# A change to a kernel

A Trainium2 kernel in raw Bass. Each change is traced through the code before it is run; then its result is given, and at the end why.

## The inputs

From the reference program:

~~~python
kernel_name = 'mk_xattn_ffn_d1_seqx_r8_9e84fe'
~~~

The reference program's inputs, by name, type and shape:

~~~text
x: float32 [4, 256, 256]
ctx_1024: float32 [4, 256, 128]
L0_xattn_Wq: float32 [256, 2048]
L0_xattn_Wk: float32 [128, 2048]
L0_xattn_Wv: float32 [128, 2048]
L0_xattn_Wo: float32 [2048, 256]
L0_xattn_gq: float32 [128]
L0_xattn_gk: float32 [128]
L0_ffn_W_fc: float32 [1024, 256]
L0_ffn_W_proj: float32 [256, 1024]
~~~

## The kernel

This version passes the check below. Parts that the changes do not touch are left out, as marked.

~~~python
import math
import concourse.bass as bass
from concourse import mybir
from contextlib import ExitStack
def xattn_ffn(nc, x, ctx, Wq, Wk, Wv, Wo, gq, gk, W_fc, W_proj, out):
    f32 = mybir.dt.float32
    f32r = mybir.dt.float32r
    bf16 = mybir.dt.bfloat16
    ALU = mybir.AluOpType
    ACT = mybir.ActivationFunctionType
    AX = mybir.AxisListType
    P = 128
    B, SQ, DIM = x.shape
    SKV, CD = ctx.shape[1:]
    D = gq.shape[0]
    H = Wq.shape[1] // D
    HID = W_fc.shape[0]
    GROUP = 64
    NT = B * SQ // P
    KC = DIM // P
    HT = HID // P
    HALF = B * SQ // 2
    QT = SQ // P
    KT = SKV // P
    T4 = HALF // P
    PAIRS = H // 2
    STEPS = B * PAIRS
    UT = 2 * KT
    NG = 2 * KC * HID // GROUP
    CHUNKS = 16
    CG = NG // CHUNKS
    EPS = 1e-5
    EPS_F = 2.0 ** -23
    CLIP = 1.00117176771164e-08
# ... lines 35 to 39 left out
    with es:
        def sb(name, shape, dt=f32):
            return es.enter_context(nc.sbuf_tensor(name, shape, dt))
        def sem(name):
            return es.enter_context(nc.semaphore(name))
        xt = sb("xt", [P, NT, DIM])
        ct = sb("ct", [P, NT, CD])
        Wqr = [sb(f"Wqr{i}", [P, KC, 2 * D]) for i in range(2)]
# ... lines 48 to 102 left out
        def kept(place, n):
            part = place[:, n * KC * 2 * D:(n + 1) * KC * 2 * D]
            return part.rearrange("p (c n) -> p c n", c=KC)
# ... lines 106 to 108 left out
        Wqh = [kept(place, n) for place, n in homes]
        Wql = [kept(place, n + 1) for place, n in homes]
# ... lines 111 to 119 left out
        def bank(name):
            return es.enter_context(nc.psum_tensor(name, [P, 512], f32))
# ... lines 122 to 129 left out
        s_g = sem("s_g")
        s_wq = [sem("s_wq0"), sem("s_wq1")]
        s_wk = [sem("s_wk0"), sem("s_wk1")]
        s_wv = sem("s_wv")
# ... lines 134 to 137 left out
        s_const = sem("s_const")
        s_gg = sem("s_gg")
        s_st = sem("s_st")
        s_mv = sem("s_mv")
# ... lines 142 to 165 left out
        wT_dve = sem("wT_dve")
        wqh_done = sem("wqh_done")
        wql_done = sem("wql_done")
        wkh_done = sem("wkh_done")
        wkl_done = sem("wkl_done")
# ... lines 171 to 186 left out
        exp_done = [sem("exp_done0"), sem("exp_done1")]
        rec_done = [sem("rec_done0"), sem("rec_done1")]
        pn_done = [sem("pn_done0"), sem("pn_done1")]
        pt_done = [sem("pt_done0"), sem("pt_done1")]
        pth_done = [sem("pth_done0"), sem("pth_done1")]
        ptl_done = [sem("ptl_done0"), sem("ptl_done1")]
        av_done = [sem("av_done0"), sem("av_done1")]
        oh_done = [sem("oh_done0"), sem("oh_done1")]
        ol_done = [sem("ol_done0"), sem("ol_done1")]
        y_done = sem("y_done")
        x1_done = sem("x1_done")
        s_table = sem("s_table")
        ssek0_done = sem("ssek0_done")
        rk0_done = sem("rk0_done")
        f1_done = sem("f1_done")
        hr_done = sem("hr_done")
        hs_done = sem("hs_done")
        sh_done = sem("sh_done")
        sl_done = sem("sl_done")
        h4_done = sem("h4_done")
        ha_done = sem("ha_done")
        f2_done = sem("f2_done")
        fs_done = sem("fs_done")
        fv_done = sem("fv_done")
        fr_done = sem("fr_done")
        yo_done = sem("yo_done")
        WARM = 26
# ... lines 214 to 219 left out
        X_CALLS = [(0, bT[0]), (1, bB), (2, bB), (3, bB), (0, bB), (1, bB), (2, bB), (3, bT[1])]
        X_AT = {4: 2, 6: 3, 7: 4, 12: 5, 20: 6, 28: 7}
        C_TILES = [slice(0, KT), slice(KT, KT + 4), slice(KT + 4, NT)]
        def pair(n):
            return 0 <= n < STEPS
        T_AT = {5: 0, 6: 1, 7: 2, 10: 3, 11: 4, 12: 5, 13: 6, 14: 7, 15: 8, 18: 9, 19: 10, 20: 11, 21: 12, 22: 13, 23: 14, 26: 15}
        block = es.enter_context(nc.Block())
        @block.sync
        def _(sp):
            def load_k(n):
                if n >= 2:
                    sp.wait_ge(wkl_done, n - 1)
                p = 2 * D * n
                sp.dma_start(Wkr[n % 2][:, :], Wk[:, p:p + 2 * D]).then_inc(s_wk[n % 2], 16)
            def load_q(n):
                if n >= 2:
                    sp.wait_ge(wql_done, n - 1)
                p = 2 * D * n
                sp.dma_start(Wqr[n % 2][:, :, :],
                             Wq.rearrange("(c p) n -> p c n", p=P)[:, :, p:p + 2 * D]).then_inc(s_wq[n % 2], 16)
            def load_wo(m):
                hs_ = slice(m * H // 2, (m + 1) * H // 2)
                sp.dma_start(Wor[:, hs_, :], Wo.rearrange("(h p) n -> p h n", p=P)[:, hs_, :]).then_inc(s_wo[m], 16)
            sp.dma_start(xt[:, 0:QT, :], x_v[:, 0:QT, :]).then_inc(s_x[0], 16)
            load_k(0)
            sp.dma_start(ct[:, 0:KT, :], ctx_v[:, 0:KT, :]).then_inc(s_c[0], 16)
            load_q(0)
            sp.dma_start(ct[:, KT:NT, :], ctx_v[:, KT:NT, :]).then_inc(s_c[1], 16)
            load_k(1)
            load_q(1)
            sp.dma_start(Wvr[:, :, :], Wv.rearrange("p (h d) -> p h d", d=D)).then_inc(s_wv, 16)
            load_wo(0)
            load_k(2)
            load_q(2)
            load_wo(1)
            sp.dma_start(xt[:, QT:NT, :], x_v[:, QT:NT, :]).then_inc(s_x[1], 16)
            load_k(3)
            load_q(3)
            for n in range(4, PAIRS):
                load_k(n)
                load_q(n)
            sp.wait_ge(ww_done, PAIRS)
            sp.dma_start(fpr[0].rearrange(flat3).rearrange("p (j d) -> p j d", j=HT),
                         W_fc.rearrange("(j p) d -> p j d", p=P)).then_inc(s_ffn[0], 16)
            sp.dma_start(fpr[1].rearrange(flat3).rearrange("p (t h) -> p t h", t=KC),
                         W_proj.rearrange("(t p) h -> p t h", p=P)).then_inc(s_ffn[1], 16)
            for n in range(NT // 2):
                sp.wait_ge(yo_done, n + 1)
                sp.dma_start(out_v[:, 2 * n:2 * n + 2, :], yo[:, 2 * n:2 * n + 2, :]).then_inc(s_out, 16)
            sp.wait_ge(s_out, 16 * NT // 2)
        @block.gpsimd
        def _(gp):
# ... lines 272 to 279 left out
            def ln_rstd(call, b, rows=1):
                s = slice(b * QT, (b + rows) * QT)
                gp.wait_ge(s_lnv, call)
                gp.tensor_tensor(rstd[:, s], lnv[:, s], mhalf[:, 0:QT * rows], ALU.pow).then_inc(s_rstd, 1)
            def ln_norm(b, call):
                gp.wait_ge(s_rstd, call)
                for t in range(b * QT, (b + 1) * QT):
                    last = gp.tensor_scalar(xn[:, t, :], xt[:, t, :], mv[:, t, 0:1], rstd[:, t:t + 1],
                                            ALU.subtract, ALU.mult)
                last.then_inc(s_xn, 1)
            def split_k_hi(n):
                gp.wait_ge(s_wk[n % 2], 16 * (n // 2 + 1))
                gp.tensor_scalar(Wkh[:, n, :], Wkr[n % 2][:, :], 1.0, 1.0, ALU.mult, ALU.mult).then_inc(wkh_done, 1)
            def split_k_lo(n):
                gp.wait_ge(wkh_done, n + 1)
                gp.tensor_tensor(Wkl[:, n, :], Wkr[n % 2][:, :], Wkh[:, n, :].bitcast(f32),
                                 ALU.subtract).then_inc(wkl_done, 1)
            def split_q_hi(n):
                gp.wait_ge(s_wq[n % 2], 16 * (n // 2 + 1))
                gp.tensor_scalar(Wqh[n], Wqr[n % 2][:, :, :], 1.0, 1.0, ALU.mult, ALU.mult).then_inc(wqh_done, 1)
            def split_q_lo(n):
                gp.wait_ge(wqh_done, n + 1)
                gp.tensor_tensor(Wql[n], Wqr[n % 2][:, :, :], Wqh[n].bitcast(f32), ALU.subtract).then_inc(wql_done, 1)
            def norms(n):
                gp.wait_ge(sqk_done, n + 1)
                gp.wait_ge(sqq_done, n + 1)
                gp.tensor_scalar(sse[:, :], ss[:, :], EPS * D, None, ALU.add).then_inc(sse_done, 1)
                gp.wait_ge(sse_done, n + 1)
                if n >= 1:
                    gp.wait_ge(qn_done, n)
                    gp.wait_ge(kn_done, n)
                gp.tensor_tensor(rr[:, :], sse[:, :], mhalf[:, 0:2 * UT], ALU.pow).then_inc(r_done, 1)
            def norm_p(n, u):
                gp.wait_ge(rec_done[u], n + 1)
                for t in range(QT):
                    last = gp.tensor_scalar(Pr[u][:, t, :], Pr[u][:, t, :], rs[u][:, t:t + 1], 1.0,
                                            ALU.mult, ALU.mult)
                last.then_inc(pn_done[u], 1)
            def ctx_low(b):
                gp.wait_ge(ch_done, b + 1)
                s = slice(KT * b, KT * (b + 1))
                gp.tensor_tensor(cl[:, s, :], ct[:, s, :], ch[:, s, :].bitcast(f32), ALU.subtract).then_inc(cl_done, 1)
            def ternary(c):
                p = c % 2
                gp.wait_ge(t_pn, c + 1)
                if c == 0:
                    gp.wait_ge(ww_done, PAIRS)
                gp.tensor_tensor(wpos[p][:, :, :], wpos[p][:, :, :], wneg[p][:, :, :], ALU.subtract).then_inc(t_dif, 1)
                gp.wait_ge(t_dif, c + 1)
                gp.tensor_tensor(wt[:, CG * c:CG * (c + 1), :], wpos[p][:, :, :],
                                 gsr[p][:, :].unsqueeze(2).broadcast_to([P, CG, GROUP]), ALU.mult).then_inc(t_done, 1)
            split_k_hi(0)
            ln_rstd(1, 0)
            gp.wait_ge(s_xn, 1)
            split_k_lo(0)
            split_q_lo(0)
            ctx_low(0)
            gp.wait_ge(sqk_done, 1)
            gp.tensor_scalar(sse[:, UT:2 * UT], ss[:, UT:2 * UT], EPS * D, None, ALU.add).then_inc(ssek0_done, 1)
            gp.wait_ge(ssek0_done, 1)
            gp.tensor_tensor(rr[:, UT:2 * UT], sse[:, UT:2 * UT], mhalf[:, 0:UT], ALU.pow).then_inc(rk0_done, 1)
            split_k_hi(1)
            split_k_lo(1)
            gp.wait_ge(sqq_done, 1)
            gp.tensor_scalar(sse[:, 0:UT], ss[:, 0:UT], EPS * D, None, ALU.add).then_inc(sse_done, 1)
            gp.wait_ge(sse_done, 1)
            gp.tensor_tensor(rr[:, 0:UT], sse[:, 0:UT], mhalf[:, 0:UT], ALU.pow).then_inc(r_done, 1)
            split_q_hi(1)
            split_q_lo(1)
            split_q_hi(2)
            split_q_lo(2)
            for i in range(-1, STEPS):
                if pair(i + 2):
                    norms(i + 2)
                if i + 3 < PAIRS:
                    split_k_hi(i + 3)
                    split_k_lo(i + 3)
                if i - 2 in T_AT:
                    ternary(T_AT[i - 2])
                if pair(i + 1):
                    norm_p(i + 1, 0)
                if i + 4 < PAIRS:
                    split_q_hi(i + 4)
                    split_q_lo(i + 4)
                if pair(i + 1):
                    norm_p(i + 1, 1)
                if i == 2:
                    ln_rstd(2, 1)
                if i == 5:
                    ln_rstd(3, 2)
                    ln_norm(2, 3)
                if i == 6:
                    ln_rstd(4, 3)
                    ln_norm(3, 4)
                if 5 <= i < B + 4:
                    ctx_low(i - 4)
                if i > PAIRS and i % PAIRS == 2:
                    ln_rstd(B + i // PAIRS, i // PAIRS - 1)
                    ln_norm(i // PAIRS - 1, B + i // PAIRS)
            ln_rstd(2 * B, B - 1)
            def rsqrt_f(g):
                gp.wait_ge(fv_done, g + 1)
                gp.tensor_tensor(fr[:, g * T4:(g + 1) * T4], fv[:, g * T4:(g + 1) * T4], mhalf[:, 0:T4],
                                 ALU.pow).then_inc(fr_done, 1)
            for m in range(2 * HT - 1):
                g, j = divmod(m, HT)
                gp.wait_ge(h4_done, m + 1)
                if j == 0:
                    gp.tensor_scalar(ha[:, g, :], h4[m % 3], 1.0, 1.0, ALU.mult, ALU.mult).then_inc(ha_done, 1)
                else:
                    gp.wait_ge(ha_done, m)
                    gp.tensor_tensor(ha[:, g, :], ha[:, g, :], h4[m % 3], ALU.add).then_inc(ha_done, 1)
# ... lines 392 to 395 left out
        def _(act):
            act.dma_start(gqt[:, :], gq.rearrange("(p o) -> p o", o=1)).then_inc(s_g, 16)
            act.dma_start(gkt[:, :], gk.rearrange("(p o) -> p o", o=1)).then_inc(s_g, 16)
            def ctx_hi(n, src):
                act.wait_ge(ct_turned, n + 1)
                s = C_TILES[n]
                act.activation(cTh[:, s, :].rearrange(flat3), src, ACT.Copy).then_inc(cth_done, 1)
            def ctx_copy(b):
                s = slice(KT * b, KT * (b + 1))
                act.activation(ch[:, s, :], ct[:, s, :], ACT.Copy).then_inc(ch_done, 1)
            def x_hi(call):
                b, src = X_CALLS[call - 1]
                act.wait_ge(x_turned, call)
                act.activation(xTh[:, b, :, :].rearrange(flat3), src[:, :], ACT.Copy).then_inc(xh_done, 1)
            def square_k(n):
                act.wait_ge(k_done, n + 1)
                if n >= 1:
                    act.wait_ge(sse_done, n)
                for j in range(UT):
                    last = act.activation(sqj[:, UT + j, :], bB[:, j * D:(j + 1) * D], ACT.Square,
                                          accum_out=ss[:, UT + j:UT + j + 1])
                last.then_inc(sqk_done, 1)
            def square_q(n):
                act.wait_ge(q_done, n + 1)
                if n >= 1:
                    act.wait_ge(sse_done, n)
                for j in range(UT):
                    last = act.activation(sqj[:, j, :], bA[:, j * D:(j + 1) * D], ACT.Square,
                                          accum_out=ss[:, j:j + 1])
                last.then_inc(sqq_done, 1)
            def q_hi(n):
                act.wait_ge(qt_done, n + 1)
                if n >= 1:
                    act.wait_ge(s_done[1], n)
                act.activation(qh[:, :, :].rearrange(flat3), bT[0][:, :], ACT.Copy).then_inc(qh_done, 1)
            def k_hi(n):
                act.wait_ge(kt_done, n + 1)
                act.activation(kh[:, :, :].rearrange(flat3), bT[1][:, :], ACT.Copy, scale=gg[:, 0:1]).then_inc(kh_done, 1)
            def exps(n, u):
                act.wait_ge(nb_done[u], n + 1)
                if n >= 1:
                    act.wait_ge(pt_done[u], n)
                for t in range(QT):
                    last = act.activation(Pr[u][:, t, :], bS[u][:, t * SKV:(t + 1) * SKV], ACT.Exp,
                                          bias=nb[u][:, t:t + 1], scale=1.0, accum_out=su[u][:, t:t + 1])
                last.then_inc(exp_done[u], 1)
            def p_hi(n, u):
                act.wait_ge(pt_done[u], n + 1)
                if n >= 1:
                    act.wait_ge(av_done[u], n)
                act.activation(PTh[u][:, :, :].rearrange(flat3), bT[u][:, :], ACT.Copy).then_inc(pth_done[u], 1)
            def o_hi(n, u):
                act.wait_ge(av_done[u], n + 1)
                if n >= 1:
                    act.wait_ge(y_done, 2 * n - 1 + u)
                act.activation(Oh[u][:, :], bO[:, u * SQ:(u + 1) * SQ], ACT.Copy).then_inc(oh_done[u], 1)
            def ternary(c):
                half, k = divmod(c, CHUNKS // 2)
                act.wait_ge(s_ffn[half], 16)
                act.activation(wb[:, CG * c:CG * (c + 1), :].rearrange(flat3),
                               fpr[half][:, CG * k:CG * (k + 1), :].rearrange(flat3), ACT.Copy, scale=2.0).then_inc(t_wb, 1)
            def wv_copy(n):
                act.wait_ge(wv_turned, n + 1)
                act.activation(WvT[:, 4 * n:4 * n + 4, :].rearrange(flat3), wv_banks[n][:, :], ACT.Copy).then_inc(wvt_done, 1)
            def ww_hi(n):
                act.wait_ge(ww_done, n + 1)
                act.activation(WWh[:, 2 * n:2 * n + 2, :].rearrange(flat3), ww_banks[n % 2][:, :],
                               ACT.Copy).then_inc(wwh_done, 1)
            def weights(n):
                act.wait_ge(w_turned, n + 1)
                act.activation((w1T[:, n, :] if n < 2 else w2T[:, 4 * (n - 2):4 * (n - 2) + 4, :].rearrange(flat3)),
                               wt_banks[n][:, :].bitcast(bf16), ACT.Copy).then_inc(wT_act, 1)
            def relu(m):
                act.wait_ge(f1_done, m + 1)
                if m >= 2:
                    act.wait_ge(hs_done, m - 1)
                act.activation(hr[m % 2], h_banks[m % 3][:, :], ACT.Relu).then_inc(hr_done, 1)
            def hidden(m):
                g, j = divmod(m, HT)
                bank_ = h_banks[m % 3]
                act.wait_ge(hs_done, m + 1)
                if g == 1:
                    act.wait_ge(f2_done, j + 1)
                elif j >= HT - 2:
                    act.wait_ge(y_done, 2 * (STEPS - HT + 1 + j))
                act.activation(sTh[:, j, :], bank_[:, :], ACT.Copy).then_inc(sh_done, 1)
                if m >= 3:
                    act.wait_ge(ha_done, m - 2)
                act.activation(h4[m % 3], bank_[:, :], ACT.Square).then_inc(h4_done, 1)
            act.wait_ge(s_const, 3)
            act.activation(sqj[:, 0, 0:1], ones[:, :], ACT.Exp).then_inc(s_table, 1)
            ctx_hi(0, bS[0][:, 0:KT * P])
            act.wait_ge(s_wq[0], 16)
            act.activation(Wqh[0], Wqr[0][:, :, :], ACT.Copy).then_inc(wqh_done, 1)
            ctx_copy(0)
            x_hi(1)
            act.wait_ge(s_table, 1)
            square_k(0)
            ctx_hi(1, bS[1][:, :])
            ctx_hi(2, bS[0][:, KT * P:2 * KT * P])
            square_q(0)
            for n in range(H // 4):
                wv_copy(n)
            act.wait_ge(s_gg, 1)
            for i in range(-2, STEPS):
                if pair(i + 1):
                    k_hi(i + 1)
                if pair(i + 2) and i > -2:
                    square_k(i + 2)
                if pair(i - 1):
                    o_hi(i - 1, 1)
                if i == -1:
                    ww_hi(0)
                    ww_hi(1)
                    ww_hi(2)
                    ww_hi(3)
                if i == 0:
                    ww_hi(6)
                    ww_hi(7)
                if i + 2 in T_AT:
                    ternary(T_AT[i + 2])
                if pair(i):
                    p_hi(i, 0)
                    p_hi(i, 1)
                if pair(i + 1):
                    exps(i + 1, 0)
                if pair(i):
                    o_hi(i, 0)
                if pair(i + 2):
                    q_hi(i + 2)
                if i in X_AT:
                    x_hi(X_AT[i])
                if pair(i + 1):
                    exps(i + 1, 1)
                if i == -1:
                    ww_hi(4)
                    ww_hi(5)
                if pair(i + 3):
                    square_q(i + 3)
                if 5 <= i < B + 4:
                    ctx_copy(i - 4)
                if i == STEPS - 2:
                    weights(0)
            weights(2)
            relu(0)
            o_hi(STEPS - 1, 1)
            relu(1)
            for m in range(2 * HT):
                hidden(m)
                if m + 2 < 2 * HT:
                    relu(m + 2)
                if m == 3:
                    x_hi(8)
        @block.tensor
        def _(pe):
            def three(dst, sth, stl, mvh, mvl, start, stop, **kw):
                pe.matmul(dst, sth, mvh, start=start, stop=False, **kw)
                pe.matmul(dst, sth, mvl, start=False, stop=False, **kw)
                return pe.matmul(dst, stl, mvh, start=False, stop=stop, **kw)
            def turn_ctx(n, dst):
                s = C_TILES[n]
                for t in range(s.start, s.stop):
                    last = pe.transpose(dst[:, (t - s.start) * P:(t - s.start + 1) * P], ct[:, t, :], ident[:, :])
                last.then_inc(ct_turned, 1)
            def turn_x(call):
                b, dst = X_CALLS[call - 1]
                pe.wait_ge(s_xn, call)
                for c in range(KC):
                    for t in range(QT):
                        last = pe.transpose(dst[:, (QT * c + t) * P:(QT * c + t + 1) * P],
                                            xn[:, QT * b + t, c * P:(c + 1) * P], ident[:, :])
                last.then_inc(x_turned, 1)
            def keys(n):
                b = n // PAIRS
                pe.wait_ge(wkl_done, min(n + 1, PAIRS))
                if n % PAIRS == 0:
                    pe.wait_ge(ctl_done, min(b + 1, 3))
                if n - 3 in X_AT:
                    pe.wait_ge(xl_done, X_AT[n - 3])
                if n >= 1:
                    pe.wait_ge(kn_done, n)
                for t in range(KT):
                    last = three(bB[:, t * 2 * D:(t + 1) * 2 * D], cTh[:, KT * b + t, :], cTl[:, KT * b + t, :],
                                 Wkh[:, n % PAIRS, :], Wkl[:, n % PAIRS, :], True, True)
                last.then_inc(k_done, 1)
            def queries(n):
                b = n // PAIRS
                pe.wait_ge(wql_done, min(n + 1, PAIRS))
                if n % PAIRS == 0:
                    pe.wait_ge(xl_done, b + 1)
                if n >= 1:
                    pe.wait_ge(qn_done, n)
                for t in range(QT):
                    s = slice(t * P, (t + 1) * P)
                    for c in range(KC):
                        last = three(bA[:, t * 2 * D:(t + 1) * 2 * D], xTh[:, b, c, s], xTl[:, b, c, s],
                                     Wqh[n % PAIRS][:, c, :], Wql[n % PAIRS][:, c, :], c == 0, c == KC - 1)
                last.then_inc(q_done, 1)
            def turn_q(n):
                pe.wait_ge(qn_done, n + 1)
                if n == 0:
                    pe.wait_ge(xl_done, 1)
                if n >= 2:
                    pe.wait_ge(ptl_done[0], n - 1)
                for t in range(QT):
                    for u in range(2):
                        last = pe.transpose(bT[0][:, u * SQ + t * P:u * SQ + (t + 1) * P], qn[:, 2 * t + u, :], ident[:, :])
                last.then_inc(qt_done, 1)
            def turn_k(n):
                pe.wait_ge(kn_done, n + 1)
                if n >= 2:
                    pe.wait_ge(ptl_done[1], n - 1)
                for t in range(KT):
                    for u in range(2):
                        last = pe.transpose(bT[1][:, u * SKV + t * P:u * SKV + (t + 1) * P], kn[:, 2 * t + u, :], ident[:, :])
                last.then_inc(kt_done, 1)
            def scores(n, u):
                if u == 0:
                    pe.wait_ge(ql_done, n + 1)
                    pe.wait_ge(kl_done, n + 1)
                if n == 0:
                    pe.wait_ge(wvt_done, H // 4)
                if n >= 1:
                    pe.wait_ge(exp_done[u], n)
                for t in range(QT):
                    s = slice(t * P, (t + 1) * P)
                    last = three(bS[u][:, t * SKV:(t + 1) * SKV], qh[:, u, s], ql[:, u, s], kh[:, u, :], kl[:, u, :],
                                 True, True)
                last.then_inc(s_done[u], 1)
            def turn_p(n, u):
                pe.wait_ge(pn_done[u], n + 1)
                ahead = min(n + 2, STEPS)
                pe.wait_ge(kl_done if u else ql_done, ahead)
                for t in range(QT):
                    for k in range(KT):
                        last = pe.transpose(bT[u][:, k * SQ + t * P:k * SQ + (t + 1) * P],
                                            Pr[u][:, t, k * P:(k + 1) * P], ident[:, :])
                last.then_inc(pt_done[u], 1)
            def attend(n, u):
                b, p = divmod(n, PAIRS)
                if u == 0 and p == 0:
                    pe.wait_ge(cl_done, b + 1)
                pe.wait_ge(ptl_done[u], n + 1)
                if u == 1:
                    pe.wait_ge(ol_done[0], n + 1)
                elif n >= 1:
                    pe.wait_ge(ol_done[1], n)
                if n == 0 and u == 0:
                    pe.wait_ge(wwl_done, PAIRS - 1)
                for k in range(KT):
                    last = three(bO[:, u * SQ:(u + 1) * SQ], ch[:, KT * b + k, :], cl[:, KT * b + k, :],
                                 PTh[u][:, k, :], PTl[u][:, k, :], k == 0, k == KT - 1)
                last.then_inc(av_done[u], 1)
            def project(n, u):
                b, p = divmod(n, PAIRS)
                pe.wait_ge(ol_done[u], n + 1)
                first = p == 0 and u == 0
                if first and b:
                    pe.wait_ge(x1_done, b)
                if n == 0:
                    pe.wait_ge(wwl_done, PAIRS)
                for t in range(QT):
                    s = slice(t * P, (t + 1) * P)
                    last = three(bY[:, t * DIM:(t + 1) * DIM], Oh[u][:, s], Ol[u][:, s],
                                 WWh[:, 2 * p + u, :], WWl[:, 2 * p + u, :],
                                 first and t == 0, False, skip_group_check=True)
                last.then_inc(y_done, 1)
            def turn_wv(n):
                if n == 2:
                    pe.wait_ge(ctl_done, 3)
                for t in range(4):
                    last = pe.transpose(wv_banks[n][:, t * P:(t + 1) * P], Wvr[:, 4 * n + t, :], ident[:, :])
                last.then_inc(wv_turned, 1)
            def wv_wo(n):
                if n % 4 == 0:
                    pe.wait_ge(s_wo[n // 4], 16)
                pe.wait_ge(wvt_done, n // 2 + 1)
                if n == 0:
                    pe.wait_ge(wvt_done, 2)
                if n >= 2:
                    pe.wait_ge(wwl_done, n - 1)
                for t in range(2):
                    last = pe.matmul(ww_banks[n % 2][:, t * DIM:(t + 1) * DIM], WvT[:, 2 * n + t, :],
                                     Wor[:, 2 * n + t, :], start=True, stop=True)
                last.then_inc(ww_done, 1)
            def turn_w(n):
                if n == 0:
                    pe.wait_ge(t_done, CHUNKS)
                    pe.wait_ge(qn_done, STEPS)
                if n == 1:
                    pe.wait_ge(kn_done, STEPS)
                if n == 2:
                    pe.wait_ge(wT_act, 1)
                if n == 3:
                    pe.wait_ge(wT_dve, 1)
                dst = wt_banks[n][:, :].bitcast(bf16)
                for t in range(8):
                    if n < 2:
                        src = w1b[:, t, n * P:(n + 1) * P]
                    else:
                        j, c = 4 * (n - 2) + t // 2, t % 2
                        src = w2b[:, c, j * P:(j + 1) * P]
                    last = pe.transpose(dst[:, t * P:(t + 1) * P], src, identb[:, :])
                last.then_inc(w_turned, 1)
            pe.wait_ge(s_const, 3)
            for _ in range(WARM):
                pe.transpose(bA[:, 0:P], ident[:, :], ident[:, :])
            pe.wait_ge(s_c[0], 16)
            turn_ctx(0, bS[0][:, 0:KT * P])
            turn_x(1)
            keys(0)
            pe.wait_ge(s_c[1], 16)
            turn_ctx(1, bS[1])
            turn_ctx(2, bS[0][:, KT * P:2 * KT * P])
            queries(0)
            pe.wait_ge(s_wv, 16)
            for n in range(H // 4):
                turn_wv(n)
            for i in range(-2, STEPS):
                if pair(i - 1):
                    attend(i - 1, 1)
                if pair(i):
                    turn_p(i, 0)
                if pair(i - 1):
                    project(i - 1, 0)
                if pair(i + 1):
                    scores(i + 1, 0)
                if pair(i):
                    turn_p(i, 1)
                if pair(i - 1):
                    project(i - 1, 1)
                if pair(i + 1):
                    scores(i + 1, 1)
                if i == -1:
                    wv_wo(4)
                    wv_wo(5)
                if pair(i):
                    attend(i, 0)
                if pair(i + 2):
                    turn_q(i + 2)
                if i in X_AT:
                    pe.wait_ge(kn_done, i + 3)
                    turn_x(X_AT[i])
                if pair(i + 3):
                    queries(i + 3)
                    keys(i + 3)
                if pair(i + 2):
                    turn_k(i + 2)
                if i == -2:
                    wv_wo(0)
                    wv_wo(1)
                    wv_wo(2)
                    wv_wo(3)
                if i == -1:
                    wv_wo(6)
                    wv_wo(7)
                if i == STEPS - 3:
                    turn_w(0)
                if i == STEPS - 2:
                    turn_w(1)
                    turn_w(2)
                    turn_w(3)
            def up(m):
                g, j = divmod(m, HT)
                if m == 0:
                    pe.wait_ge(wT_act, 2)
                    pe.wait_ge(wT_dve, 1)
                if m == 1:
                    pe.wait_ge(wT_dve, 2)
                if m == 2:
                    pe.wait_ge(ptl_done[0], STEPS)
                if j == 0:
                    pe.wait_ge(xl_done, B + 2 * (g + 1))
                if m >= 3:
                    pe.wait_ge(sl_done, m - 2)
                dst = h_banks[m % 3][:, :].rearrange("p (r t) -> p r t", r=2)
                for c in range(KC):
                    w = w1T[:, c, j * P:(j + 1) * P]
                    pe.matmul(dst, w, xTh[:, 2 * g:2 * g + 2, c, :], start=c == 0, stop=False)
                    last = pe.matmul(dst, w, xTl[:, 2 * g:2 * g + 2, c, :], start=False, stop=c == KC - 1)
                last.then_inc(f1_done, 1)
            def down(m):
                g, j = divmod(m, HT)
                pe.wait_ge(sl_done, m + 1)
                if m == 0:
                    for u in range(2):
                        pe.wait_ge(exp_done[u], STEPS)
                if m == HT:
                    pe.wait_ge(x1_done, B)
                    pe.wait_ge(ol_done[1], STEPS)
                for t in range(T4):
                    dst = f_banks[g][t // 2][:, (t % 2) * DIM:(t % 2 + 1) * DIM]
                    s = slice(t * P, (t + 1) * P)
                    for part in (sTh, sTl):
                        last = pe.matmul(dst, part[:, j, s], w2T[:, j, :], start=j == 0 and t % 2 == 0 and part is sTh,
                                         stop=False, skip_group_check=True)
                last.then_inc(f2_done, 1)
            def sums_f(g):
                parts = [ha[:, g, :]]
                if g == 0:
                    pe.wait_ge(ha_done, HT)
                    pe.wait_ge(xl_done, 2 * B)
                else:
                    pe.wait_ge(ha_done, 2 * HT - 1)
                    pe.wait_ge(h4_done, 2 * HT)
# ... lines 801 to 807 left out
            up(0)
            attend(STEPS - 1, 1)
            up(1)
            project(STEPS - 1, 0)
            up(2)
            project(STEPS - 1, 1)
            for m in range(2 * HT):
                if m == 2 * HT - 1:
# ... lines 816 to 824 left out
        def _(dve):
            def ln_first(b, rows=1):
                for t in range(b * QT, (b + rows) * QT):
                    last = dve.bn_stats(stats[:, t, :], xt[:, t, :])
                last.then_inc(s_st, 1)
            def ln_second(b, call, rows=1):
                dve.wait_ge(s_st, call)
                for t in range(b * QT, (b + rows) * QT):
                    last = dve.bn_aggr(mv[:, t, :], stats[:, t, :])
                last.then_inc(s_mv, 1)
                dve.wait_ge(s_mv, call)
                s = slice(b * QT, (b + rows) * QT)
                dve.tensor_scalar(lnv[:, s], mv[:, s, 1], EPS, None, ALU.add).then_inc(s_lnv, 1)
            def ln_norm(b, call):
                dve.wait_ge(s_rstd, call)
                for t in range(b * QT, (b + 1) * QT):
                    last = dve.tensor_scalar(xn[:, t, :], xt[:, t, :], mv[:, t, 0:1], rstd[:, t:t + 1],
                                             ALU.subtract, ALU.mult)
                last.then_inc(s_xn, 1)
            def low(dst, src, hi):
                return dve.tensor_tensor(dst, src, hi.bitcast(f32), ALU.subtract)
            def ctx_lo(n, src):
                dve.wait_ge(cth_done, n + 1)
                s = C_TILES[n]
                low(cTl[:, s, :].rearrange(flat3), src, cTh[:, s, :].rearrange(flat3)).then_inc(ctl_done, 1)
            def x_lo(call):
                b, src = X_CALLS[call - 1]
                dve.wait_ge(xh_done, call)
                low(xTl[:, b, :, :].rearrange(flat3), src[:, :], xTh[:, b, :, :].rearrange(flat3)).then_inc(xl_done, 1)
            def q_norm(n):
                dve.wait_ge(r_done, n + 1)
                if n >= 1:
                    dve.wait_ge(qt_done, n)
                dve.tensor_tensor(qn[:, :, :], bA[:, :].rearrange("p (t d) -> p t d", t=UT),
                                  rr[:, 0:UT].unsqueeze(2).broadcast_to([P, UT, D]), ALU.mult).then_inc(qn_done, 1)
            def k_norm(n):
                if n == 0:
                    dve.wait_ge(rk0_done, 1)
                else:
                    dve.wait_ge(kt_done, n)
                dve.tensor_tensor(kn[:, :, :], bB[:, :].rearrange("p (t d) -> p t d", t=UT),
                                  rr[:, UT:2 * UT].unsqueeze(2).broadcast_to([P, UT, D]), ALU.mult).then_inc(kn_done, 1)
            def q_lo(n):
                dve.wait_ge(qh_done, n + 1)
                low(ql[:, :, :].rearrange(flat3), bT[0][:, :], qh[:, :, :].rearrange(flat3)).then_inc(ql_done, 1)
            def k_lo(n):
                dve.wait_ge(kh_done, n + 1)
                dve.scalar_tensor_tensor(kl[:, :, :].rearrange(flat3), bT[1][:, :], gg[:, 0:1],
                                         kh[:, :, :].rearrange(flat3).bitcast(f32),
                                         ALU.mult, ALU.subtract).then_inc(kl_done, 1)
            def maxes(n, u):
                dve.wait_ge(s_done[u], n + 1)
                dve.tensor_reduce(nb[u][:, :], bS[u][:, :].rearrange("p (t k) -> p t k", t=QT), AX.X,
                                  ALU.max, negate=True).then_inc(nb_done[u], 1)
            def recip(n, u):
                dve.wait_ge(exp_done[u], n + 1)
                if n >= 1:
                    dve.wait_ge(pn_done[u], n)
                dve.reciprocal(rs[u][:, :], su[u][:, :]).then_inc(rec_done[u], 1)
            def p_lo(n, u):
                dve.wait_ge(pth_done[u], n + 1)
                low(PTl[u][:, :, :].rearrange(flat3), bT[u][:, :], PTh[u][:, :, :].rearrange(flat3)).then_inc(ptl_done[u], 1)
            def o_lo(n, u):
                dve.wait_ge(oh_done[u], n + 1)
                low(Ol[u][:, :], bO[:, u * SQ:(u + 1) * SQ], Oh[u][:, :]).then_inc(ol_done[u], 1)
            def t_scale(c):
                w2x = wb[:, CG * c:CG * (c + 1), :]
                dve.wait_ge(t_wb, c + 1)
                dve.tensor_reduce(gsum[:, :], w2x, AX.X, ALU.add, apply_absolute_value=True).then_inc(t_sum, 1)
                if c >= 2:
                    dve.wait_ge(t_done, c - 1)
                dve.wait_ge(t_sum, c + 1)
                dve.tensor_scalar(gsr[c % 2][:, :], gsum[:, :], 0.5 / GROUP, CLIP, ALU.mult, ALU.max).then_inc(t_scr, 1)
            def t_compare(c):
                w2x = wb[:, CG * c:CG * (c + 1), :]
                scale = gsr[c % 2][:, :].unsqueeze(2).broadcast_to([P, CG, GROUP])
                dve.wait_ge(t_scr, c + 1)
                dve.tensor_tensor(wpos[c % 2][:, :, :], w2x, scale, ALU.is_gt)
                dve.scalar_tensor_tensor(wneg[c % 2][:, :, :], w2x, -1.0, scale, ALU.mult, ALU.is_gt).then_inc(t_pn, 1)
            def residual(b):
                dve.wait_ge(y_done, 2 * PAIRS * (b + 1))
                dst = xt[:, QT * b:QT * (b + 1), :].rearrange(flat3)
                dve.tensor_tensor(dst, bY[:, :], dst, ALU.add).then_inc(x1_done, 1)
            def ww_lo(n):
                dve.wait_ge(wwh_done, n + 1)
                s = slice(2 * n, 2 * n + 2)
                low(WWl[:, s, :].rearrange(flat3), ww_banks[n % 2][:, :], WWh[:, s, :].rearrange(flat3)).then_inc(wwl_done, 1)
            def weights(n):
                dve.wait_ge(w_turned, n + 1)
                dve.tensor_copy((w1T[:, n, :] if n < 2 else w2T[:, 4 * (n - 2):4 * (n - 2) + 4, :].rearrange(flat3)),
                                wt_banks[n][:, :].bitcast(bf16)).then_inc(wT_dve, 1)
            dve.wait_ge(s_x[0], 16)
            ln_first(0)
            ln_second(0, 1)
            ctx_lo(0, bS[0][:, 0:KT * P])
            ln_norm(0, 1)
            dve.wait_ge(s_g, 32)
            dve.scalar_tensor_tensor(gg[:, :], gqt[:, :], math.sqrt(D), gkt[:, :], ALU.mult, ALU.mult).then_inc(s_gg, 1)
            x_lo(1)
            ctx_lo(1, bS[1][:, :])
            ctx_lo(2, bS[0][:, KT * P:2 * KT * P])
            k_norm(0)
            q_norm(0)
            q_lo(0)
            for i in range(-1, STEPS):
                if pair(i + 1):
                    k_lo(i + 1)
                if pair(i - 1):
                    o_lo(i - 1, 1)
                if i == -1:
                    ww_lo(0)
                    ww_lo(1)
                    ww_lo(2)
                    ww_lo(3)
                if i == 0:
                    ww_lo(6)
                    ww_lo(7)
                if pair(i + 1):
                    maxes(i + 1, 0)
                if pair(i):
                    p_lo(i, 0)
                if pair(i + 2):
                    q_norm(i + 2)
                if pair(i + 1):
                    maxes(i + 1, 1)
                    recip(i + 1, 0)
                if pair(i + 2):
                    k_norm(i + 2)
                if pair(i):
                    p_lo(i, 1)
                    o_lo(i, 0)
                if i > 0 and i % PAIRS == 0:
                    residual(i // PAIRS - 1)
                if pair(i + 2):
                    q_lo(i + 2)
                if i in X_AT:
                    x_lo(X_AT[i])
                if pair(i + 1):
                    recip(i + 1, 1)
                if i == -1:
                    ww_lo(4)
                    ww_lo(5)
                if i - 1 in T_AT:
                    t_compare(T_AT[i - 1])
                if i in T_AT:
                    t_scale(T_AT[i])
                if i == 1:
                    dve.wait_ge(s_x[1], 16)
                    ln_first(1)
                    ln_second(1, 2)
                if i == 2:
                    ln_first(2)
                    ln_second(2, 3)
                if i == 3:
                    ln_norm(1, 2)
                if i == 4:
                    ln_first(3)
                    ln_second(3, 4)
                if i > PAIRS and i % PAIRS == 1:
                    ln_first(i // PAIRS - 1)
                    ln_second(i // PAIRS - 1, B + i // PAIRS)
                if i == STEPS - 2:
                    weights(1)
            def relu_square(m):
                dve.wait_ge(hr_done, m + 1)
                u = h_banks[m % 3][:, :]
                dve.tensor_tensor(u, u, hr[m % 2], ALU.mult).then_inc(hs_done, 1)
            def hidden_lo(m):
                dve.wait_ge(sh_done, m + 1)
                dve.wait_ge(h4_done, m + 1)
                low(sTl[:, m % HT, :], h_banks[m % 3][:, :], sTh[:, m % HT, :]).then_inc(sl_done, 1)
            def mean_square(g):
                dve.wait_ge(fs_done, g + 1)
                dve.tensor_scalar(fv[:, g * T4:(g + 1) * T4], fs_bank[:, g * T4:(g + 1) * T4], 1.0 / HID, EPS_F,
                                  ALU.mult, ALU.add).then_inc(fv_done, 1)
            def finish(g, half):
                dve.wait_ge(fr_done, g + 1)
                dve.wait_ge(f2_done, HT * (g + 1))
                for t in range(2):
                    src = f_banks[g][half][:, t * DIM:(t + 1) * DIM]
                    n = g * T4 + 2 * half + t
                    last = dve.scalar_tensor_tensor(yo[:, n, :], src, fr[:, n:n + 1], xt[:, n, :], ALU.mult, ALU.add)
                last.then_inc(yo_done, 1)
            weights(3)
            relu_square(0)
            o_lo(STEPS - 1, 1)
            relu_square(1)
            hidden_lo(0)
            relu_square(2)
            hidden_lo(1)
            residual(B - 1)
            dve.wait_ge(x1_done, B)
            ln_first(B - 1)
            ln_second(B - 1, 2 * B)
            ln_norm(B - 1, 2 * B)
            for m in range(2, 2 * HT):
                if m + 1 < 2 * HT:
# ... lines 1022 to 1034 left out
_INS = ['x', 'ctx_1024', 'L0_xattn_Wq', 'L0_xattn_Wk', 'L0_xattn_Wv', 'L0_xattn_Wo', 'L0_xattn_gq', 'L0_xattn_gk',
        'L0_ffn_W_fc', 'L0_ffn_W_proj']
def kernel(**inputs):
# ... lines 1038 to 1043 left out
    for name in _INS:
        a = np.ascontiguousarray(inputs[name])
        arrays[f"in_{name}"] = a
        args.append(nc.dram_tensor(f"in_{name}", a.shape, mybir.dt.from_np(a.dtype), kind="ExternalInput").ap())
    args.append(nc.dram_tensor("out", arrays["in_x"].shape, mybir.dt.float32, kind="ExternalOutput").ap())
# ... lines 1049 to 1052 left out
~~~

## The check

Each version is built for the chip and then run in the instruction-level simulator with its race detector on. The run must end, and the outputs must be finite and agree with the reference within bounds. A version can fail by a data race, a semaphore race, a deadlock, NaN or inf, wrong values, a read of memory that it has not written, or a refusal by the build. The simulator fills memory that was never written with NaN and refuses most reads of bytes that still belong to an earlier tile. The race detector takes semaphore waits and drains, with what follows from them, as order. Queue order serves between TensorE's matmuls and transposes, except in the row-tile case below; on another engine it does not order a compute instruction's write after an earlier compute instruction's read, whatever the distance. It also counts as data races, when nothing orders them, two engines on one PSUM bank and 32-partition quadrant, reads included; two matmuls from different row tiles of one tiling mode into one bank and quadrant; and two Pool instructions in which different Q7 cores both read or both write the same 16 partitions, the cores being counted from each operand's start partition. A wait on an engine's compute instruction covers its earlier compute instructions. Most reads of SBUF or PSUM bytes last written under another tensor's name are refused, padding included.

## Change 1, to the kernel above

~~~diff
--- before.py
+++ after.py
@@ -196,6 +196,9 @@
         y_done = sem("y_done")
         x1_done = sem("x1_done")
         s_table = sem("s_table")
+        wqh0_done = sem("wqh0_done")
+        wqh1_done = sem("wqh1_done")
+        wql1_done = sem("wql1_done")
         ssek0_done = sem("ssek0_done")
         rk0_done = sem("rk0_done")
         f1_done = sem("f1_done")
@@ -232,8 +235,10 @@
                 p = 2 * D * n
                 sp.dma_start(Wkr[n % 2][:, :], Wk[:, p:p + 2 * D]).then_inc(s_wk[n % 2], 16)
             def load_q(n):
-                if n >= 2:
-                    sp.wait_ge(wql_done, n - 1)
+                if n == 3:
+                    sp.wait_ge(wql1_done, 1)
+                elif n >= 2:
+                    sp.wait_ge(wql_done, max(n - 2, 1))
                 p = 2 * D * n
                 sp.dma_start(Wqr[n % 2][:, :, :],
                              Wq.rearrange("(c p) n -> p c n", p=P)[:, :, p:p + 2 * D]).then_inc(s_wq[n % 2], 16)
@@ -298,7 +303,10 @@
                 gp.wait_ge(s_wq[n % 2], 16 * (n // 2 + 1))
                 gp.tensor_scalar(Wqh[n], Wqr[n % 2][:, :, :], 1.0, 1.0, ALU.mult, ALU.mult).then_inc(wqh_done, 1)
             def split_q_lo(n):
-                gp.wait_ge(wqh_done, n + 1)
+                if n == 0:
+                    gp.wait_ge(wqh0_done, 1)
+                else:
+                    gp.wait_ge(wqh_done, n - 1)
                 gp.tensor_tensor(Wql[n], Wqr[n % 2][:, :, :], Wqh[n].bitcast(f32), ALU.subtract).then_inc(wql_done, 1)
             def norms(n):
                 gp.wait_ge(sqk_done, n + 1)
@@ -333,19 +341,17 @@
             gp.wait_ge(s_xn, 1)
             split_k_lo(0)
             split_q_lo(0)
-            ctx_low(0)
             gp.wait_ge(sqk_done, 1)
             gp.tensor_scalar(sse[:, UT:2 * UT], ss[:, UT:2 * UT], EPS * D, None, ALU.add).then_inc(ssek0_done, 1)
             gp.wait_ge(ssek0_done, 1)
             gp.tensor_tensor(rr[:, UT:2 * UT], sse[:, UT:2 * UT], mhalf[:, 0:UT], ALU.pow).then_inc(rk0_done, 1)
-            split_k_hi(1)
-            split_k_lo(1)
             gp.wait_ge(sqq_done, 1)
             gp.tensor_scalar(sse[:, 0:UT], ss[:, 0:UT], EPS * D, None, ALU.add).then_inc(sse_done, 1)
             gp.wait_ge(sse_done, 1)
             gp.tensor_tensor(rr[:, 0:UT], sse[:, 0:UT], mhalf[:, 0:UT], ALU.pow).then_inc(r_done, 1)
-            split_q_hi(1)
-            split_q_lo(1)
+            split_k_hi(1)
+            split_k_lo(1)
+            ctx_low(0)
             split_q_hi(2)
             split_q_lo(2)
             for i in range(-1, STEPS):
@@ -486,7 +492,7 @@
             act.activation(sqj[:, 0, 0:1], ones[:, :], ACT.Exp).then_inc(s_table, 1)
             ctx_hi(0, bS[0][:, 0:KT * P])
             act.wait_ge(s_wq[0], 16)
-            act.activation(Wqh[0], Wqr[0][:, :, :], ACT.Copy).then_inc(wqh_done, 1)
+            act.activation(Wqh[0], Wqr[0][:, :, :], ACT.Copy).then_inc(wqh0_done, 1)
             ctx_copy(0)
             x_hi(1)
             act.wait_ge(s_table, 1)
@@ -494,31 +500,33 @@
             ctx_hi(1, bS[1][:, :])
             ctx_hi(2, bS[0][:, KT * P:2 * KT * P])
             square_q(0)
+            act.wait_ge(s_gg, 1)
+            k_hi(0)
             for n in range(H // 4):
                 wv_copy(n)
-            act.wait_ge(s_gg, 1)
-            for i in range(-2, STEPS):
-                if pair(i + 1):
+            q_hi(0)
+            square_q(1)
+            for i in range(-1, STEPS):
+                if pair(i + 1) and i >= 0:
                     k_hi(i + 1)
-                if pair(i + 2) and i > -2:
+                if pair(i + 2):
                     square_k(i + 2)
                 if pair(i - 1):
                     o_hi(i - 1, 1)
-                if i == -1:
-                    ww_hi(0)
-                    ww_hi(1)
-                    ww_hi(2)
-                    ww_hi(3)
-                if i == 0:
-                    ww_hi(6)
-                    ww_hi(7)
                 if i + 2 in T_AT:
                     ternary(T_AT[i + 2])
+                if i == 0:
+                    for n in range(4, PAIRS):
+                        ww_hi(n)
                 if pair(i):
                     p_hi(i, 0)
                     p_hi(i, 1)
+                if i == STEPS - 1:
+                    weights(2)
                 if pair(i + 1):
                     exps(i + 1, 0)
+                if i == STEPS - 2:
+                    weights(0)
                 if pair(i):
                     o_hi(i, 0)
                 if pair(i + 2):
@@ -528,15 +536,12 @@
                 if pair(i + 1):
                     exps(i + 1, 1)
                 if i == -1:
-                    ww_hi(4)
-                    ww_hi(5)
+                    for n in range(4):
+                        ww_hi(n)
                 if pair(i + 3):
                     square_q(i + 3)
                 if 5 <= i < B + 4:
                     ctx_copy(i - 4)
-                if i == STEPS - 2:
-                    weights(0)
-            weights(2)
             relu(0)
             o_hi(STEPS - 1, 1)
             relu(1)
@@ -580,7 +585,10 @@
                 last.then_inc(k_done, 1)
             def queries(n):
                 b = n // PAIRS
-                pe.wait_ge(wql_done, min(n + 1, PAIRS))
+                if n == 1:
+                    pe.wait_ge(wql1_done, 1)
+                else:
+                    pe.wait_ge(wql_done, min(max(n, 1), PAIRS - 1))
                 if n % PAIRS == 0:
                     pe.wait_ge(xl_done, b + 1)
                 if n >= 1:
@@ -708,10 +716,14 @@
             turn_ctx(1, bS[1])
             turn_ctx(2, bS[0][:, KT * P:2 * KT * P])
             queries(0)
+            turn_k(0)
             pe.wait_ge(s_wv, 16)
             for n in range(H // 4):
                 turn_wv(n)
-            for i in range(-2, STEPS):
+            turn_q(0)
+            queries(1)
+            keys(1)
+            for i in range(-1, STEPS):
                 if pair(i - 1):
                     attend(i - 1, 1)
                 if pair(i):
@@ -727,8 +739,10 @@
                 if pair(i + 1):
                     scores(i + 1, 1)
                 if i == -1:
-                    wv_wo(4)
-                    wv_wo(5)
+                    wv_wo(0)
+                    wv_wo(1)
+                    wv_wo(2)
+                    wv_wo(3)
                 if pair(i):
                     attend(i, 0)
                 if pair(i + 2):
@@ -741,18 +755,15 @@
                     keys(i + 3)
                 if pair(i + 2):
                     turn_k(i + 2)
-                if i == -2:
-                    wv_wo(0)
-                    wv_wo(1)
-                    wv_wo(2)
-                    wv_wo(3)
                 if i == -1:
+                    wv_wo(4)
+                    wv_wo(5)
                     wv_wo(6)
                     wv_wo(7)
                 if i == STEPS - 3:
                     turn_w(0)
+                    turn_w(1)
                 if i == STEPS - 2:
-                    turn_w(1)
                     turn_w(2)
                     turn_w(3)
             def up(m):
@@ -916,29 +927,29 @@
             dve.wait_ge(s_x[0], 16)
             ln_first(0)
             ln_second(0, 1)
+            ln_norm(0, 1)
             ctx_lo(0, bS[0][:, 0:KT * P])
-            ln_norm(0, 1)
             dve.wait_ge(s_g, 32)
             dve.scalar_tensor_tensor(gg[:, :], gqt[:, :], math.sqrt(D), gkt[:, :], ALU.mult, ALU.mult).then_inc(s_gg, 1)
             x_lo(1)
+            dve.wait_ge(s_wq[1], 16)
+            dve.tensor_copy(Wqh[1], Wqr[1][:, :, :]).then_inc(wqh1_done, 1)
+            dve.wait_ge(wqh1_done, 1)
+            dve.tensor_tensor(Wql[1], Wqr[1][:, :, :], Wqh[1].bitcast(f32), ALU.subtract).then_inc(wql1_done, 1)
             ctx_lo(1, bS[1][:, :])
             ctx_lo(2, bS[0][:, KT * P:2 * KT * P])
             k_norm(0)
+            k_lo(0)
             q_norm(0)
             q_lo(0)
             for i in range(-1, STEPS):
-                if pair(i + 1):
+                if pair(i + 1) and i >= 0:
                     k_lo(i + 1)
                 if pair(i - 1):
                     o_lo(i - 1, 1)
-                if i == -1:
-                    ww_lo(0)
-                    ww_lo(1)
-                    ww_lo(2)
-                    ww_lo(3)
                 if i == 0:
-                    ww_lo(6)
-                    ww_lo(7)
+                    for n in range(4, PAIRS):
+                        ww_lo(n)
                 if pair(i + 1):
                     maxes(i + 1, 0)
                 if pair(i):
@@ -947,6 +958,11 @@
                     q_norm(i + 2)
                 if pair(i + 1):
                     maxes(i + 1, 1)
+                if i == STEPS - 2:
+                    weights(1)
+                if i == STEPS - 1:
+                    weights(3)
+                if pair(i + 1):
                     recip(i + 1, 0)
                 if pair(i + 2):
                     k_norm(i + 2)
@@ -962,8 +978,8 @@
                 if pair(i + 1):
                     recip(i + 1, 1)
                 if i == -1:
-                    ww_lo(4)
-                    ww_lo(5)
+                    for n in range(4):
+                        ww_lo(n)
                 if i - 1 in T_AT:
                     t_compare(T_AT[i - 1])
                 if i in T_AT:
@@ -983,8 +999,6 @@
                 if i > PAIRS and i % PAIRS == 1:
                     ln_first(i // PAIRS - 1)
                     ln_second(i // PAIRS - 1, B + i // PAIRS)
-                if i == STEPS - 2:
-                    weights(1)
             def relu_square(m):
                 dve.wait_ge(hr_done, m + 1)
                 u = h_banks[m % 3][:, :]
@@ -1005,7 +1019,6 @@
                     n = g * T4 + 2 * half + t
                     last = dve.scalar_tensor_tensor(yo[:, n, :], src, fr[:, n:n + 1], xt[:, n, :], ALU.mult, ALU.add)
                 last.then_inc(yo_done, 1)
-            weights(3)
             relu_square(0)
             o_lo(STEPS - 1, 1)
             relu_square(1)
~~~

### Trace

1. The hunks, in order.
   - New semaphores `wqh0_done`, `wqh1_done` and `wql1_done`.
   - `load_q`: changed waits before refilling `Wqr`.
   - `split_q_lo`: changed wait.
   - Pool prologue: `split_q_hi(1)` and `split_q_lo(1)` go; `split_k_*(1)` and `ctx_low(0)` move later.
   - ACT: `Wqh[0]` signals `wqh0_done`; `k_hi(0)`, `q_hi(0)` and `square_q(1)` move ahead of a loop that now starts at -1; `ww_hi(0..3)` goes to the end of trip -1, `ww_hi(4..7)` to trip 0; `weights(0)` and `weights(2)` move.
   - PE: `queries` waits change; `turn_k(0)`, `turn_q(0)`, `queries(1)` and `keys(1)` move ahead of the loop; `wv_wo(0..3)` sits mid-trip -1, `wv_wo(4..7)` at its end; `turn_w(1)` is earlier.
   - DVE: `ln_norm` goes before `ctx_lo`; the split of `Wq` pair 1 is new; `k_lo(0)` is earlier; `ww_lo(0..3)` goes to the end of trip -1, `ww_lo(4..7)` to trip 0; `weights(1)` and `weights(3)` move.

2. Sizes. `X_CALLS` has eight entries over b = 0..3 twice, so B = 4. `queries` waits `xl_done` at multiples of `PAIRS`, and `X_AT` supplies calls 2, 3, 4 for later rows before the last four. `T_AT` and `X_AT` keys reach 28, which fits PAIRS = 8, STEPS = 32, H = 16. The pair indices `wv_wo(0)` to `wv_wo(7)` agree.

3. Do the new counts match? `wql_done` is now raised by n = 0, 2, 3, ..., 7, so it reads 1 after n = 0 and n after n ≥ 2. `load_q(2)` waits max(0, 1) = 1, which is pair 0's low split. `load_q(3)` waits `wql1_done`. `load_q(4)` waits 2, which is pair 2. `queries(0)` waits 1, `queries(2)` waits 2, `queries(7)` waits 7, and later ones 7. `wqh_done` is now raised only by Pool from n = 2, giving 1 there, and `split_q_lo(2)` waits n - 1 = 1. All agree.

4. Does the DVE split of pair 1 read or write unordered bytes? `dve.wait_ge(s_wq[1], 16)` covers the load of `Wqr[1]`. The second load of that slot is gated by `wql1_done`, so the semaphore cannot reach 32 before that wait is met. The low part follows `dve.wait_ge(wqh1_done, 1)`, a semaphore wait, which the Trainium skill's Vector engine page names among the things that remove a stale same-engine read after write. Both operands are SBUF, legal for this engine. The home of `Wqh[1]` is in lines left out, so its earlier owner cannot be examined.

5. PSUM in the prologue. `turn_k(0)` writes `bT[1]` after `kn_done` 1, and `turn_q(0)` overwrites `bT[0]` after `xl_done` 1, so call 1 of x has been read out. `queries(1)` waits `qn_done` 1 before touching `bA`, and `keys(1)` waits `kn_done` 1 before `bB`. `wv_banks` and `ww_banks` are defined in lines left out.

6. Can the prologue complete? PE `turn_k(0)` needs `k_norm(0)` on DVE, which needs `rk0_done` on Pool, which needs `square_k(0)` and so `keys(0)`, already issued. Pool reaches `rk0_done` after `split_q_lo(0)`, which needs only `wqh0_done`. DVE `k_lo(0)` needs `k_hi(0)`, which needs `kt_done` 1 and `s_gg`. ACT then does `wv_copy(0..3)` and `q_hi(0)`. `turn_wv(2)` waits `ctl_done` 3, and `ctx_lo(2)` precedes `k_norm(0)`. `q_norm(0)` needs `r_done` 1, from `square_q(0)`. Nothing blocks there.

7. Trip i = -1 on PE, in issue order: `scores(0,0)`, `scores(0,1)`, then `wv_wo(0)`, `wv_wo(1)`, `wv_wo(2)`, `wv_wo(3)`, then `turn_q(1)`, `queries(2)`, `keys(2)`, `turn_k(1)`, `wv_wo(4..7)`. The moved block has the line
   `if n >= 2: pe.wait_ge(wwl_done, n - 1)`,
   so `wv_wo(2)` needs `wwl_done` ≥ 1. Only `ww_lo` raises `wwl_done`. Has `ww_lo(0)` been reached by then?

8. Trip i = -1 on DVE, in order: `maxes(0,0)`, `q_norm(1)`, `maxes(0,1)`, `recip(0,0)`, `k_norm(1)`, `q_lo(1)`, `recip(0,1)`, and only then `ww_lo(0..3)`. `q_norm(1)` needs `qt_done` 1 and `r_done` 2; `norms(1)` on Pool can run because `keys(1)` and `queries(1)` precede the loop and ACT runs `square_q(1)` and `square_k(1)` early. `k_norm(1)` needs `kt_done` 1, from `turn_k(0)`. Then `q_lo(1)` executes `dve.wait_ge(qh_done, 2)`.

9. Who gives `qh_done` its second increment? ACT `q_hi(1)` on trip -1, through `if pair(i + 2): q_hi(i + 2)`, which first does `act.wait_ge(qt_done, 2)`. `qt_done` is raised once per `turn_q`: 1 from `turn_q(0)`, 2 from `turn_q(1)`. On PE, `turn_q(1)` sits behind `wv_wo(2)`. A queue's wait holds everything after it in that engine's program.

10. The cycle: PE at `wv_wo(2)` waits for `wwl_done` 1; DVE has not reached `ww_lo(0)` because it stands at `q_lo(1)` waiting for `qh_done` 2; ACT stands at `q_hi(1)` waiting for `qt_done` 2; PE would raise that only in `turn_q(1)`, after `wv_wo(2)`. ACT's own `ww_hi(0)`, which `ww_lo(0)` also needs, sits behind `q_hi(1)` too. No alternative incrementer exists: `ww_lo`, `q_hi` and `turn_q` have no other printed call reaching these counts.

11. Did the earlier arrangement have the same shape? There, `wv_wo(0..3)` ran at the end of trip -2, and both `ww_hi(0..3)` and `ww_lo(0..3)` ran near the top of trip -1, before `q_hi(1)` and `q_lo(1)`. When PE met `wv_wo(4)` with its wait for 3, those increments did not depend on `turn_q(1)`. The change puts the consumers after `q_lo(1)` yet keeps the producers before `turn_q(1)`.

12. Remaining places, briefly. `turn_w(1)` at i = 29 waits `kn_done` 32, which DVE reaches at its own trip 29. `weights(2)` on ACT at trip 31 waits `w_turned` 3, from `turn_w(2)` at PE trip 30. `load_k` is unaltered. `sums_f` is partly left out, and `down` and `sums_f` lie after the stall.

13. Weighing. The counts of the split semaphores hold, and no race was found among the operations before the stall. The cycle of step 10 depends on no timing: every schedule stops at `wv_wo(2)`. A deadlock in trip -1 is the forecast.

Verdict before the run: it deadlocks (chance of passing: 3 in 100).

### Result

The version deadlocked.

~~~text
DeadlockException: Deadlock detected!
simulate(): machine quiescent with 27 timeline(s) still parked — deadlock:
  core 0 I-158: parked on SemWait { wait: SyncWait { sync_type: semaphore, id: 170, ant_name: Some("rec_done1"), wait_mode: sem_ge_imm, wait_value: Some(1), wait_reg: None }, receive_overhead_ns: 35 }
  core 0 I-2270: parked on SemWait { wait: SyncWait { sync_type: semaphore, id: 135, ant_name: Some("wwl_done"), wait_mode: sem_ge_imm, wait_value: Some(1), wait_reg: None }, receive_overhead_ns: 29 }
  core 0 I-5556: parked on SemWait { wait: SyncWait { sync_type: semaphore, id: 159, ant_name: Some("qh_done"), wait_mode: sem_ge_imm, wait_value: Some(2), wait_reg: None }, receive_overhead_ns: 7 }
[cut]
~~~

## Trying a fix

Step 10 found this cycle. I-2270 on `wwl_done` 1 is `wv_wo(2)`; I-5556 on `qh_done` 2 is `q_lo(1)`; I-158 on `rec_done1` 1 is Pool's `norm_p(0, 1)`, behind them. The cut part likely holds `q_hi(1)`. `wv_wo(2)` and `wv_wo(3)` must follow `turn_q(1)`.

~~~diff
--- before.py
+++ after.py
@@ -742,6 +742,4 @@
                     wv_wo(0)
                     wv_wo(1)
-                    wv_wo(2)
-                    wv_wo(3)
                 if pair(i):
                     attend(i, 0)
@@ -757,4 +755,6 @@
                     turn_k(i + 2)
                 if i == -1:
+                    wv_wo(2)
+                    wv_wo(3)
                     wv_wo(4)
                     wv_wo(5)
~~~

`turn_q(1)` now precedes every wait for `wwl_done`, so `q_hi(1)`, `q_lo(1)` and then `ww_lo(0)` can run. `wv_wo(6)` needs `wwl_done` 5, which `ww_lo(4)` gives after `k_lo(1)`; `turn_k(1)` already precedes it. The bank order and counts stay. The remaining risk is a fault the stall hid, chiefly in the left-out homes of `Wqh[1]` and `Wql[1]` or the moved `weights` calls. Chance of passing: 80 in 100.

The patched version passed the check.

The run confirms that the wait cycle is gone and that the check finds no fault behind it; the patched version was not run on a chip. The patch cures the fault. It gives up issuing `wv_wo(2)` and `wv_wo(3)` mid-trip, ahead of `turn_q(1)`, `queries(2)`, `keys(2)` and `turn_k(1)`. The cause's "must follow `turn_q(1)`" is too strong: moving `ww_hi(0)`, `ww_hi(1)`, `ww_lo(0)` and `ww_lo(1)` before `q_hi(1)` and `q_lo(1)` would also break the cycle.

## Why change 1 failed

The rule comes from the code: PE, DVE and ACT each run their program in order, so a wait holds back every later increment of that engine. The original was protected because `ww_hi(0)` and `ww_lo(0)` ran before `q_hi(1)` and `q_lo(1)`. The Trainium skill's page on debugging hangs lists an unsatisfiable set of semaphore waits as a cause, so a chip would hang too (not run).

The trace in hindsight. Steps 7 to 10 decided it, and they hold: two of the three waits are printed in the message, and the third, on ACT, follows from the code. The owner of the bytes of `Wqh[1]` (step 4) and the banks behind `wv_banks` and `ww_banks` (step 5) rest on lines left out. The patched version keeps the split of pair 1 and the order of the `wv_wo` calls among themselves, and it passed, so the checker found nothing there. No second fault showed.

To carry over. When blocks that pass buffers between engines are moved within software-pipelined loops, compare each engine's new program order: a producer whose wait needs its consumer must not precede a step that the consumer's queue has to wait for before it reaches the consumer.
